# Folding the TensorE ring wait and the operand wait on `s_read` into one count per ring event, driven by a `SOURCE` table

A Trainium2 kernel in raw Bass, reviewed for correctness before it was run.

## The reference

~~~python
import numpy as np
import jax
import jax.numpy as jnp
def _softmax(x, axis=-1):
    return jax.nn.softmax(x, axis=axis)
def _gelu(x):
    return jax.nn.gelu(x, approximate=True)
def _silu(x):
    return jax.nn.silu(x)
def _sigmoid(x):
    return jax.nn.sigmoid(x)
def _layernorm(x, axis=-1, eps=1e-05):
    m = jnp.mean(x, axis=axis, keepdims=True)
    v = jnp.var(x, axis=axis, keepdims=True)
    return (x - m) / jnp.sqrt(v + eps)
def _scatter_add(tgt, idx, src, axis=0):
    return tgt.at[idx].add(src)
def _segment_sum(src, seg, n):
    return jax.ops.segment_sum(src, seg, n)
kernel_name = 'mk_lm_tower_d1_tok_ids256_r4_a6aacb'
def setup_inputs(seed: int=0):
    np.random.seed(seed)
    _w = jnp.asarray
    def _rec_inputs():
        import jax
        import jax.numpy as jnp
        _rk = jax.random.key(seed)
        x = jax.random.randint(jax.random.fold_in(_rk, 1), (4, 2048), 0, 99990, jnp.int32)
        itok_BS_0_99998 = jax.random.randint(jax.random.fold_in(_rk, 21), (4, 2048), 0, 99999, jnp.int32)
        return (x, itok_BS_0_99998)
    x, itok_BS_0_99998 = _rec_inputs()
    def _L0_tok_setup():
        import jax, jax.numpy as jnp
        import numpy as np
        NUM_EMBEDDINGS = 25000
        EMBED_DIM = 64
        BATCH, SEQ = (16, 1024)
        key = jax.random.key(seed)
        k1, k2, k3 = jax.random.split(key, 3)
        input_one = jax.random.randint(k1, (BATCH, SEQ), 0, NUM_EMBEDDINGS, dtype=jnp.int64 if jax.config.jax_enable_x64 else jnp.int32)
        input_two = jax.random.randint(k2, (BATCH, SEQ), 0, NUM_EMBEDDINGS, dtype=input_one.dtype)
        weight = jax.random.normal(k3, (NUM_EMBEDDINGS, EMBED_DIM), dtype=jnp.float32)
        return {'input_one': input_one, 'input_two': input_two, 'weight': weight}
    _L0_tok_all = _L0_tok_setup()
    _L0_tok_in = {k: v for k, v in _L0_tok_all.items() if k in ('weight',)}
    del _L0_tok_all
    def _L0_attn_setup():
        import jax, jax.numpy as jnp
        import numpy as np
        B, N, C, H = (4, 512, 64, 16)
        D = C // H
        key = jax.random.key(seed)
        k1, k2, k3 = jax.random.split(key, 3)
        x = jax.random.normal(k1, (B, N, C), dtype=jnp.float32)
        w_qkv = jax.random.normal(k2, (C, 3 * C), dtype=jnp.float32) * C ** (-0.5)
        b_qkv = jnp.zeros((3 * C,), dtype=jnp.float32)
        w_proj = jax.random.normal(k3, (C, C), dtype=jnp.float32) * C ** (-0.5)
        b_proj = jnp.zeros((C,), dtype=jnp.float32)
        return {'x': x, 'w_qkv': w_qkv, 'b_qkv': b_qkv, 'w_proj': w_proj, 'b_proj': b_proj}
    _L0_attn_all = _L0_attn_setup()
    _L0_attn_in = {k: v for k, v in _L0_attn_all.items() if k in ('w_qkv', 'b_qkv', 'w_proj', 'b_proj')}
    del _L0_attn_all
    def _L0_ffn_setup():
        import jax, jax.numpy as jnp
        import numpy as np
        NUM_EXPERTS = 8
        TOP_K = 2
        B, S, D = (8, 2048, 64)
        def _moe(tokens, router_w, w1, b1, w2, b2):
            N = tokens.shape[0]
            E = router_w.shape[0]
            logits = tokens.astype(jnp.float32) @ router_w.astype(jnp.float32).T
            probs = jax.nn.softmax(logits, axis=-1)
            rw, re = jax.lax.top_k(probs, TOP_K)
            if TOP_K > 1:
                rw = rw / jnp.maximum(rw.sum(-1, keepdims=True), 1e-12)
            rw = rw.astype(tokens.dtype)
            combine = jnp.zeros((N, E), tokens.dtype).at[jnp.arange(N)[:, None], re].set(rw)
            out = tokens
            for e in range(E):
                h = jax.nn.gelu(tokens @ w1[e] + b1[e], approximate=False)
                y = h @ w2[e] + b2[e]
                out = out + combine[:, e:e + 1] * y
            return out
        key = jax.random.key(seed)
        ks = jax.random.split(key, 4)
        scale = 1.0 / np.sqrt(D).astype(np.float32)
        return {'input_embeddings': jax.random.normal(ks[0], (B, S, D), jnp.float32), 'router_w': jax.random.normal(ks[1], (NUM_EXPERTS, D), jnp.float32) * scale, 'w1': jax.random.normal(ks[2], (NUM_EXPERTS, D, D), jnp.float32) * scale, 'b1': jnp.zeros((NUM_EXPERTS, D), jnp.float32), 'w2': jax.random.normal(ks[3], (NUM_EXPERTS, D, D), jnp.float32) * scale, 'b2': jnp.zeros((NUM_EXPERTS, D), jnp.float32)}
    _L0_ffn_all = _L0_ffn_setup()
    _L0_ffn_in = {k: v for k, v in _L0_ffn_all.items() if k in ('router_w', 'w1', 'b1', 'w2', 'b2')}
    del _L0_ffn_all
    return {'x': x, 'itok_BS_0_99998': itok_BS_0_99998, 'L0_tok_weight': _L0_tok_in['weight'], 'L0_attn_w_qkv': _L0_attn_in['w_qkv'], 'L0_attn_b_qkv': _L0_attn_in['b_qkv'], 'L0_attn_w_proj': _L0_attn_in['w_proj'], 'L0_attn_b_proj': _L0_attn_in['b_proj'], 'L0_ffn_router_w': _L0_ffn_in['router_w'], 'L0_ffn_w1': _L0_ffn_in['w1'], 'L0_ffn_b1': _L0_ffn_in['b1'], 'L0_ffn_w2': _L0_ffn_in['w2'], 'L0_ffn_b2': _L0_ffn_in['b2']}
def reference(x, itok_BS_0_99998, L0_tok_weight, L0_attn_w_qkv, L0_attn_b_qkv, L0_attn_w_proj, L0_attn_b_proj, L0_ffn_router_w, L0_ffn_w1, L0_ffn_b1, L0_ffn_w2, L0_ffn_b2):
    import jax
    import jax.numpy as jnp
    def _L0_tok_ref(input_one, input_two, weight):
        import jax, jax.numpy as jnp
        import numpy as np
        NUM_EMBEDDINGS = 25000
        EMBED_DIM = 64
        BATCH, SEQ = (16, 1024)
        e1 = weight[input_one]
        e2 = weight[input_two]
        same = (input_one == input_two)[..., None]
        return jnp.where(same, e1, e1 + e2)
    def _L0_attn_ref(x, w_qkv, b_qkv, w_proj, b_proj):
        import jax, jax.numpy as jnp
        import numpy as np
        B, N, C, H = (4, 512, 64, 16)
        D = C // H
        b, n, c = x.shape
        qkv = x @ w_qkv + b_qkv
        qkv = qkv.reshape(b, n, 3, H, D)
        q = jnp.transpose(qkv[:, :, 0], (0, 2, 1, 3))
        k = jnp.transpose(qkv[:, :, 1], (0, 2, 1, 3))
        v = jnp.transpose(qkv[:, :, 2], (0, 2, 1, 3))
        attn = jnp.einsum('bhqd,bhkd->bhqk', q, k)
        attn = jax.nn.softmax(attn, axis=-1)
        out = jnp.einsum('bhqk,bhkd->bhqd', attn, v)
        out = jnp.transpose(out, (0, 2, 1, 3)).reshape(b, n, c)
        return out @ w_proj + b_proj
    def _L0_ffn_ref(input_embeddings, router_w, w1, b1, w2, b2):
        import jax, jax.numpy as jnp
        import numpy as np
        NUM_EXPERTS = 8
        TOP_K = 2
        B, S, D = (8, 2048, 64)
        def _moe(tokens, router_w, w1, b1, w2, b2):
            N = tokens.shape[0]
            E = router_w.shape[0]
            logits = tokens.astype(jnp.float32) @ router_w.astype(jnp.float32).T
            probs = jax.nn.softmax(logits, axis=-1)
            rw, re = jax.lax.top_k(probs, TOP_K)
            if TOP_K > 1:
                rw = rw / jnp.maximum(rw.sum(-1, keepdims=True), 1e-12)
            rw = rw.astype(tokens.dtype)
            combine = jnp.zeros((N, E), tokens.dtype).at[jnp.arange(N)[:, None], re].set(rw)
            out = tokens
            for e in range(E):
                h = jax.nn.gelu(tokens @ w1[e] + b1[e], approximate=False)
                y = h @ w2[e] + b2[e]
                out = out + combine[:, e:e + 1] * y
            return out
        b, s, d = input_embeddings.shape
        tokens = input_embeddings.reshape(b * s, d)
        return _moe(tokens, router_w, w1, b1, w2, b2).reshape(b, s, d)
    h = _L0_tok_ref(x, itok_BS_0_99998, L0_tok_weight)
    h = h + _L0_attn_ref(_layernorm(h, axis=-1), L0_attn_w_qkv, L0_attn_b_qkv, L0_attn_w_proj, L0_attn_b_proj)
    h = h + _L0_ffn_ref(_layernorm(h, axis=-1), L0_ffn_router_w, L0_ffn_w1, L0_ffn_b1, L0_ffn_w2, L0_ffn_b2)
    return h
_drawn_inputs = setup_inputs
def setup_inputs(seed=0):
    import zlib
    import numpy as np
    out = dict(_drawn_inputs(seed))
    spreads = {'L0_attn_b_qkv': (0.0, 0.1),
     'L0_attn_b_proj': (0.0, 0.1),
     'L0_ffn_b1': (0.0, 0.425),
     'L0_ffn_b2': (0.0, 0.314)}
    factors = {}
    for name, (base, spread) in spreads.items():
        noise = np.random.default_rng([zlib.crc32(name.encode()), seed]).standard_normal(out[name].shape)
        drawn = base * np.exp(spread * noise) if base else spread * noise
        out[name] = jnp.asarray(drawn.astype(out[name].dtype))
    for name, factor in factors.items():
        out[name] = (out[name] * factor).astype(out[name].dtype)
    return out
~~~

## The kernel before

This version passed the check below.

Parts that the change does not touch are left out, as marked.

~~~python
from contextlib import ExitStack
import concourse.bass as bass
from concourse import mybir
from concourse.alu_op_type import AluOpType as ALU
ACT = mybir.ActivationFunctionType
AX = mybir.AxisListType
F32 = mybir.dt.float32
BF16 = mybir.dt.bfloat16
I32 = mybir.dt.int32
P = 128
VOCAB, C = 25000, 64
B, N = 4, 2048
H, D = 16, 4
E = 8
EPS = 1e-5
TILES = N // P
QUARTERS = 4
QT = TILES // QUARTERS
BLK = QT * P
BLOCKS = B * QUARTERS
GROUPS, HG = 4, 4
STRIP = 32
TERMS = [(0, 0), (0, 1), (0, 2), (1, 0), (1, 1), (2, 0)]
KROWS = D * len(TERMS)
PARTS = 3
STORES = 2 * len(TERMS)
UNITS = GROUPS
SLOTS = 32
BODY = UNITS * SLOTS
SCORES = 2 * BODY
CHUNKS = UNITS * TILES
LEAD = 10
PV_LAG = 5
PBUF = 4
VW = D + 1
SCORE_BANKS = 3
O_EVAC = 3
O_TURN = 8
M_TURN = 26
EMBED, LN1_SUM, LN1_VAR, TURN_X, QKV, STORE, GATHER = 0, 1, 4, 9, 13, 14, 20
TURN_A, PROJ, LN2_SUM, LN2_VAR, TURN_X2, ROUTER, NUMER, ROUTE, TURN_G = 12, 15, 16, 20, 28, 32, 34, 36, 44
UP, PICK0, PICK1, DOWN = 49, 52, 54, 59
RING_KINDS = ("max", "turn_o", "turn_m", "turn_x", "qkv", "turn_a", "proj", "turn_x2", "router",
              "turn_g", "up0", "up1", "pick0", "pick1", "down")
PRO = [(EMBED, "embed"), (LN1_SUM, "ln1_sum"), (LN1_VAR, "ln1_var"), (TURN_X, "turn_x"), (QKV, "qkv"),
       (STORE, "store"), (GATHER, "gather")]
MOE = [(TURN_A, "turn_a"), (PROJ, "proj"), (LN2_SUM, "ln2_sum"), (LN2_VAR, "ln2_var"),
       (TURN_X2, "turn_x2"), (ROUTER, "router"), (NUMER, "numer"), (ROUTE, "route"), (TURN_G, "turn_g"), (UP, "up0"),
       (UP, "up1"), (PICK0, "pick0"), (PICK1, "pick1"), (DOWN, "down")]
def events_of(first, last, pro, moe):
    out = []
    for r in range(BODY + (SLOTS if last else 0)):
        ahead = r + SLOTS + LEAD
        if not (last and ahead >= BODY):
            out.append((r, "max", ahead // SLOTS, ahead % SLOTS))
        u = r // SLOTS
        if r % SLOTS == O_TURN and not (first and u == 0) and u <= UNITS:
            out.append((r, "turn_o", u - 1, 0))
        if r % SLOTS == M_TURN and not (last and u + 1 >= UNITS):
            out.append((r, "turn_m", u + 1, 0))
        out += [(r, kind, 0, 0) for at, kind in PRO if pro and at == r]
        out += [(r, kind, 0, 0) for at, kind in MOE if moe and at == r]
    return out
class Part:
    def __init__(self, start, stop, events, at_ring, at_read, first=False, last=False):
        self.start, self.stop, self.events, self.first, self.last = start, stop, events, first, last
        self.at_ring, self.at_read = at_ring, at_read
        self.ring, self.read = [], []
        ring = read = 0
        for e in events:
            self.ring.append(ring)
            self.read.append(read)
            if e[1] in RING_KINDS:
                ring += 1
                read += e[1] not in ("up0", "up1")
        self.rings, self.reads = ring, read
    def ring_at(self, i, n):
        return self.counted(i, self.rings, self.at_ring + self.ring[n])
    def read_at(self, i, n):
        return self.counted(i, self.reads, self.at_read + self.read[n])
    def counted(self, i, each, at):
        return i * each + (at - self.start * each) if self.start != self.stop else at
    def find(self, kind, unit=0, item=0):
        for n, e in enumerate(self.events):
            if e[1:] == (kind, unit, item):
                return n
        raise KeyError((kind, unit, item))
    def after(self):
        turns = max(self.stop - self.start, 1)
        return self.at_ring + turns * self.rings, self.at_read + turns * self.reads
def plan():
    parts, at = [], (0, 0)
    def add(start, stop, events, **kw):
        nonlocal at
        parts.append(Part(start, stop, events, *at, **kw))
        at = parts[-1].after()
    add(0, QUARTERS, [(0, kind, 0, 0) for _, kind in PRO])
    head = [(n, "max", n // SLOTS, n % SLOTS) for n in range(SLOTS + LEAD)] + [(SLOTS + LEAD, "turn_m", 0, 0)]
    add(0, 0, head)
    add(0, 0, events_of(True, False, True, False), first=True)
    with_pro = BLOCKS - QUARTERS
    add(1, with_pro, events_of(False, False, True, True))
    add(with_pro, BLOCKS - 1, events_of(False, False, False, True))
    add(BLOCKS - 1, BLOCKS - 1, events_of(False, True, False, True), last=True)
    add(BLOCKS, BLOCKS, [(0, kind, 0, 0) for _, kind in MOE])
    for p in parts:
        assert p.stop - p.start <= 1 or p.rings % 2 == 0
    return parts
PROLOGUE, HEAD, *BODIES, TAIL = plan()
def run_bodies(eng, emit):
    for part in BODIES:
        if part.stop == part.start:
            emit(part, part.start)
        else:
            with eng.Fori(part.start, part.stop) as i:
                emit(part, i)
def run_prologue(eng, emit):
    emit(PROLOGUE, 0)
    with eng.Fori(1, QUARTERS) as x:
        emit(PROLOGUE, x)
def wait(eng, sem, value):
    if not isinstance(value, int) or value > 0:
        eng.wait_ge(sem, value)
def build(nc, x, itok, table, w_qkv, b_qkv, w_proj, b_proj, router_w, w1, b1, w2, b2, out):
    with ExitStack() as ctx:
        def sb(name, shape, dt=F32):
            return ctx.enter_context(nc.sbuf_tensor(name, shape, dt))
        def sem(name):
            return ctx.enter_context(nc.semaphore(name))
        q_rows = nc.dram_tensor("q_rows", (BLOCKS, GROUPS, P, BLK), BF16, kind="Internal").ap()
        k_rows = nc.dram_tensor("k_rows", (B, GROUPS, P, N), BF16, kind="Internal").ap()
        ps = ctx.enter_context(nc.psum_tensor("ps", [P, 8, 512], F32))
        SCORE, OBANK = 4, 7
        ident = sb("ident", [P, P])
        ident16 = sb("ident16", [P, P], BF16)
        wqkv = sb("wqkv", [C + 1, 3 * C])
        wproj = sb("wproj", [C + 1, C])
        wroute = sb("wroute", [C, E])
        w1s = sb("w1s", [C + 1, E * C])
        w2s = sb("w2s", [P, E // 2, C])
        b2s = sb("b2s", [PARTS * E, C])
        b2r = sb("b2r", [PARTS * E, C])
        b2p = sb("b2p", [PARTS * E, PARTS, C], BF16)
        pick = sb("pick", [PARTS * E, E // 2, P], BF16)
        minus_half = sb("minus_half", [P, QT])
        order = sb("order", [P, E])
        ids = sb("ids", [P, 2, B * TILES], I32)
        idsf = sb("idsf", [P, 2, B * TILES])
        negf = sb("negf", [P, 2, B * TILES])
        rows = sb("rows", [P, 2, B * TILES + QT], I32)
        differ_i = sb("differ_i", [P, B * TILES], I32)
        differ = sb("differ", [P, B * TILES])
        hid = sb("hid", [P, B * TILES, C])
        v_all = sb("v_all", [P, BLOCKS, QT, H * VW])
        row_now = sb("row_now", [P, 2, QT], I32)
        emb = sb("emb", [P, 2, QT, C])
        h0 = sb("h0", [P, QT, C])
        ln = [{k: sb(f"ln{n}_{k}", [P, QT] if k in ("sum", "var", "y", "t") else [P, QT, C])
               for k in ("sum", "var", "y", "t", "xc", "sq", "xn")} for n in (1, 2)]
        xT = sb("xT", [C + 1, BLK])
        part = sb("part", [P, PARTS, BLK], BF16)
        rest = sb("rest", [P, BLK])
        k_slot = sb("k_slot", [P, GROUPS, HG, N], BF16)
        q_slot = sb("q_slot", [P, UNITS, BLK], BF16)
        v_slot = sb("v_slot", [P, GROUPS, TILES, HG * VW])
        q_full = sb("q_full", [P, 2, BLK], BF16)
        prob = sb("prob", [P, PBUF, HG, BLK])
        half_max = sb("half_max", [P, 2, QT * HG])
        neg_max = sb("neg_max", [P, QT, HG])
        rest_max = sb("rest_max", [P, QT, HG])
        m_cols = sb("m_cols", [P, QT, P], BF16)
        o_rows = sb("o_rows", [P, BLK])
        recip = sb("recip", [P, QT, HG])
        attn = sb("attn", [P, QT, C])
        aT = sb("aT", [C + 1, BLK])
        h1 = sb("h1", [P, QT, C])
        x2T = sb("x2T", [C + 1, BLK])
        logits = sb("logits", [P, QT, E])
        top = sb("top", [P, QT])
        pr = sb("pr", [P, QT, E])
        gate = sb("gate", [P, QT, E])
        hot = sb("hot", [P, QT, E])
        g_rest = sb("g_rest", [P, QT, E])
        g_cols = sb("g_cols", [P, QT, PARTS * E], BF16)
        gT = sb("gT", [PARTS * E, BLK], BF16)
        act_h = sb("act_h", [P, 2, 2, BLK])
        gated = sb("gated", [P, E // 2, BLK])
        res = sb("res", [P, QT, C])
        s_passed = sem("waits_passed")
        s_zeroed = sem("pool_zeroed")
        s_const = sem("constants_ready")
        s_w = sem("weights_loaded")
        s_b2 = sem("b2_steps")
        s_ones = sem("token_ones_ready")
        s_kzero = sem("key_slots_zero")
        s_kones = sem("key_strips_one")
        s_opsum = sem("output_bank_zeroed")
        s_ids = sem("ids_loaded")
        s_idstep = sem("id_steps")
        s_row = sem("rows_ready")
        s_rownow = sem("row_now_ready")
        s_gather = sem("gathered")
        s_mask = sem("second_masked")
        s_emb = sem("embedded")
        s_hid = sem("hidden_kept")
        s_sum = [sem(f"ln{n}_sum_ready") for n in (1, 2)]
        s_sq = [sem(f"ln{n}_squares_ready") for n in (1, 2)]
# ... lines 208 to 218 left out
        s_fill = sem("ring_filled")
        s_read = sem("ring_read")
        s_neg = sem("neg_max_ready")
        s_pmax = sem("max_steps")
# ... lines 223 to 249 left out
        def turn_of(p, i, kind):
            if kind in [k for _, k in MOE]:
                return i - 1
            return i if p is PROLOGUE else i + QUARTERS
        LNP_STEPS, VAR_STEPS, ROUTE_STEPS, MAX_STEPS = 7, 1, 19, 3
        @block.sync
        def _(sp):
# ... lines 257 to 300 left out
            def body(p, i):
                if any(e[1] == "store" for e in p.events):
                    store_rows(i + QUARTERS)
                    wait(sp, s_store, (i + QUARTERS + 1) * (16 * STORES))
                for u in range(UNITS if not p.last else 0):
                    wait(sp, s_exp, i * SCORES + (u + 1) * 2 * SLOTS)
                    load_q(u, i + 1)
                    load_k(u, i + 1)
                    if u == 1 and not p.first:
                        store_out(i - 1)
                if p.last:
# ... lines 312 to 321 left out
        def _(pool):
# ... lines 323 to 404 left out
            def side(p, i, kind):
# ... lines 406 to 410 left out
                elif kind == "ln1_var":
                    ln_scale(0, k)
                elif kind == "qkv":
                    split_qk(k)
                elif kind == "ln2_sum":
# ... lines 416 to 440 left out
            def prologue(p, xb):
                for _, kind, _, _ in p.events:
                    side(p, xb, kind)
                    if kind == "ln1_var":
                        gather(xb + 1)
            run_prologue(pool, prologue)
            pool.wait_ge(s_read, HEAD.at_read)
            for g in range(GROUPS):
                copy_v(g, 0)
            split_max(0, 0)
            def body(p, i):
                n_turn = {e[2]: n for n, e in enumerate(p.events) if e[1] == "turn_m"}
                for n, (r, kind, unit, item) in enumerate(p.events):
                    if kind == "max" and item == SLOTS - 1:
                        if unit - 1 in n_turn:
                            turned = p.ring_at(i, n_turn[unit - 1]) + 1
                        elif p.first:
                            turned = HEAD.at_ring + HEAD.rings
                        else:
                            left = BODY - (SLOTS * (UNITS - 1) + M_TURN) - 1
                            turned = p.ring_at(i, 0) - left
# ... lines 462 to 464 left out
                    side(p, i, kind)
                    if kind == "max" and r % SLOTS == 12 and item is not None:
                        g = r // SLOTS - 1
                        if g >= 0 and not p.last and g < UNITS - 1:
                            wait(pool, s_pv, i * CHUNKS + (g + 1) * TILES)
                            copy_v(g, i + 1)
                        if g == -1 and not p.first:
                            wait(pool, s_pv, i * CHUNKS)
                            copy_v(UNITS - 1, i)
            run_bodies(pool, body)
            for _, kind, _, _ in TAIL.events:
                side(TAIL, BLOCKS, kind)
            pool.wait_ge(s_gather, (BLOCKS + 1) * 2 * QT * 16)
        @block.vector
        def _(dve):
# ... lines 480 to 518 left out
                step(nc.vector.tensor_tensor(hot[:], lg, wide(top[:]), ALU.is_equal))
                step(nc.vector.tensor_tensor(hot[:], hot[:], by_order, ALU.mult))
                step(nc.vector.tensor_reduce(top[:], hot[:], AX.X, ALU.max))
                step(nc.vector.tensor_tensor(hot[:], by_order, wide(top[:]), ALU.is_equal))
                step(nc.vector.tensor_tensor(g, g, hot[:], ALU.add))
                step(nc.vector.tensor_tensor(g, g, pr[:], ALU.mult))
                step(nc.vector.reduce_sum(top[:], g, AX.X))
                step(nc.vector.tensor_scalar(top[:], top[:], 1e-12, None, ALU.max))
                step(nc.vector.reciprocal(top[:], top[:]))
                assert n[0] + 2 == ROUTE_STEPS
                nc.vector.tensor_tensor(g, g, wide(top[:]), ALU.mult).then_inc(s_gate, 1)
            def by_tile(bank, width):
                return ps[:, bank, 0:QT * width].rearrange("p (t c) -> p t c", c=width)
            def event(p, i, n):
                r, kind, unit, item = p.events[n]
                k = turn_of(p, i, kind)
                use = p.at_ring + p.ring[n]
                bank = 2 * (use % 2)
                done = p.read_at(i, n) + 1
                if kind in RING_KINDS and kind not in ("up0", "up1"):
                    wait(dve, s_fill, p.ring_at(i, n) + 1)
                if kind == "max":
                    q, j, h = item // 8, (item // 2) % HG, item % 2
                    if item == 0:
                        wait(dve, s_neg, i * UNITS + unit)
                    nc.vector.tensor_reduce(half_max[:, h, HG * q + j:HG * q + j + 1], ps[:, bank:bank + 2, :],
                                            AX.XY, ALU.max, negate=True).then_inc(s_read, 1)
                    if item == SLOTS - 1:
                        wait(dve, s_read, done)
                        wait(dve, s_mcols, i * UNITS + unit)
                        nc.vector.tensor_tensor(flat(neg_max[:]), half_max[:, 0, :], half_max[:, 1, :],
                                                ALU.min).then_inc(s_neg, 1)
                elif kind == "turn_m":
                    if not (p is HEAD or p.first and unit < 2):
                        wait(dve, s_exp, i * SCORES + (unit - 1) * 2 * SLOTS)
                    nc.vector.tensor_tensor(q_full[:, unit % 2, :], ps[:, bank, :], q_slot[:, unit % UNITS, :],
                                            ALU.add).then_inc(s_read, 1)
                elif kind == "turn_o":
                    ot = ps[:, bank, :].rearrange("p (q j r) -> p q j r", q=QT, r=STRIP)
                    wait(dve, s_read, done - 1)
                    nc.vector.reciprocal(recip[:], ot[:, :, :, D]).then_inc(s_rec, 1)
                    wait(dve, s_rec, i * UNITS + unit + 1)
                    g = unit % UNITS
                    dst = attn[:, :, g * HG * D:(g + 1) * HG * D].rearrange("p q (j d) -> p q j d", d=D)
                    nc.vector.tensor_tensor(dst, ot[:, :, :, 0:D],
                                            recip[:].unsqueeze(3).to_broadcast([P, QT, HG, D]),
                                            ALU.mult).then_inc(s_read, 1)
                elif kind == "ln1_sum":
                    wait(dve, s_emb, k + 1)
                    stand_alone(dve)
                    ln_sum(0, h0, k)
                elif kind == "ln1_var":
                    ln_var(0, k)
                elif kind == "turn_x":
                    nc.vector.tensor_copy(xT[0:C, :], ps[0:C, bank, :]).then_inc(s_read, 1)
                elif kind == "qkv":
                    wait(dve, s_store, k * (16 * STORES))
                    nc.vector.tensor_copy(part[:, 0, :], ps[:, bank, :]).then_inc(s_hi, 1)
                    wait(dve, s_hi, k + 1)
                    nc.vector.tensor_tensor(rest[:], ps[:, bank, :], part[:, 0, :], ALU.subtract)\
                        .then_inc(s_rest, 1)
                    dst = v_all[:, bass.ds(k, 1), :, :].rearrange("p a t (h w) -> p (a t h) w", w=VW)
                    nc.vector.tensor_copy(dst[:, :, 0:D], ps[:, bank + 1, 0:QT * C]
                                          .rearrange("p (h d) -> p h d", d=D)).then_inc(s_read, 1)
                elif kind == "turn_a":
                    nc.vector.tensor_copy(aT[0:C, :], ps[0:C, bank, :]).then_inc(s_read, 1)
                elif kind == "proj":
                    nc.vector.tensor_tensor(h1[:], by_tile(bank, C), hid[:, bass.ds(k * QT, QT), :], ALU.add)\
                        .then_inc(s_read, 1)
                elif kind == "ln2_sum":
                    wait(dve, s_read, done - 1)
                    stand_alone(dve)
                    ln_sum(1, h1, k)
                elif kind == "ln2_var":
                    ln_var(1, k)
                elif kind == "turn_x2":
                    nc.vector.tensor_copy(x2T[0:C, :], ps[0:C, bank, :]).then_inc(s_read, 1)
                elif kind == "router":
                    nc.vector.tensor_copy(logits[:], by_tile(bank, E)).then_inc(s_read, 1)
                    wait(dve, s_read, done)
                    step, _ = link(dve, s_route, k * ROUTE_STEPS)
                    stand_alone(dve)
                    step(nc.vector.tensor_reduce(top[:], logits[:], AX.X, ALU.max))
                    step(nc.vector.tensor_tensor(logits[:], logits[:], wide(top[:]), ALU.subtract))
                elif kind == "route":
                    route(k)
                elif kind == "turn_g":
                    nc.vector.tensor_copy(gT[:], ps[0:PARTS * E, bank, :]).then_inc(s_read, 1)
                elif kind in ("pick0", "pick1"):
                    a = int(kind[-1])
                    wait(dve, s_gelu, k * 2 + a + 1)
                    nc.vector.tensor_tensor(gated[:, 2 * a:2 * a + 2, :], ps[:, bank:bank + 2, :],
                                            act_h[:, a, :, :], ALU.mult).then_inc(s_read, 1)
                elif kind == "down":
                    wait(dve, s_free, (k + 1) * 16)
                    nc.vector.tensor_tensor(res[:], by_tile(bank, C), h1[:], ALU.add).then_inc(s_read, 1)
                    wait(dve, s_read, done)
                    nc.vector.tensor_tensor(res[:], res[:], ln[1]["xn"][:], ALU.add).then_inc(s_res, 1)
            def run(p, i):
                for n in range(len(p.events)):
                    event(p, i, n)
            run_prologue(dve, run)
            run(HEAD, 0)
            run_bodies(dve, run)
            run(TAIL, BLOCKS)
        @block.scalar
        def _(act):
            act.wait_ge(s_kzero, 1)
            for j in range(HG):
                strip = k_slot[STRIP * j:STRIP * j + STRIP, :, j, :]
                nc.scalar.activation(strip, strip, ACT.Copy, bias=1.0).then_inc(s_kones, 1)
            def side(p, i, n):
                r, kind, unit, item = p.events[n]
                k = turn_of(p, i, kind)
                bank = 2 * ((p.at_ring + p.ring[n]) % 2)
                if kind == "numer":
                    wait(act, s_route, k * ROUTE_STEPS + 2)
                    nc.scalar.activation(pr[:], logits[:], ACT.Exp).then_inc(s_pex, 1)
                elif kind in ("up0", "up1"):
                    wait(act, s_fill, p.ring_at(i, n) + 1)
                    nc.scalar.activation(act_h[:, int(kind[-1]), :, :], ps[:, bank:bank + 2, :], ACT.Gelu)\
                        .then_inc(s_gelu, 1)
            def body(p, i):
                turned = {e[2]: n for n, e in enumerate(p.events) if e[1] == "turn_o"}
                for r in range(BODY + (O_EVAC + 1 if p.last else 0)):
                    for blk in (2 * r, 2 * r + 1) if r < BODY else ():
                        kc, j = blk // HG, blk % HG
                        wait(act, s_score, i * SCORES + blk + 1)
                        if j == 0 and not (p.first and kc < PBUF):
                            wait(act, s_pv, i * CHUNKS + kc - PBUF + 1)
                        nc.scalar.activation(prob[:, kc % PBUF, j, :], ps[:, SCORE + blk % SCORE_BANKS, :],
                                             ACT.Exp).then_inc(s_exp, 1)
                    if r % SLOTS == O_EVAC and not (p.first and r < SLOTS):
                        u = r // SLOTS - 1
                        wait(act, s_pv, i * CHUNKS + TILES * (u + 1))
                        if u - 1 in turned:
                            wait(act, s_fill, p.ring_at(i, turned[u - 1]) + 1)
                        elif u < 0:
                            since = BODY - ((UNITS - 1) * SLOTS + O_TURN)
                            wait(act, s_fill, p.ring_at(i, 0) - since)
                        nc.scalar.activation(o_rows[:], ps[:, OBANK, :], ACT.Copy).then_inc(s_orow, 1)
                    for n, e in enumerate(p.events):
                        if e[0] == r:
                            side(p, i, n)
            run_bodies(act, body)
            for n in range(len(TAIL.events)):
                side(TAIL, BLOCKS, n)
        @block.tensor
        def _(pe):
            pe.wait_ge(s_w, 16 * 11)
            pe.wait_ge(s_const, 4 + 2 + 2 * PARTS)
            pe.wait_ge(s_b2, 5)
            pe.wait_ge(s_ones, 4)
            pe.wait_ge(s_opsum, 1)
            def tiles(bank, rows_, width=P):
                return [ps[0:rows_, bank, width * t:width * t + width] for t in range(QT)]
            def fill(p, i, n):
                r, kind, unit, item = p.events[n]
                k = turn_of(p, i, kind)
                bank = 2 * ((p.at_ring + p.ring[n]) % 2)
                def after(kind_):
                    wait(pe, s_read, p.read_at(i, p.find(kind_)) + 1)
                if kind == "max":
                    q, j, h = item // 8, (item // 2) % HG, item % 2
                    u = unit % UNITS
                    if item == 0:
                        wait(pe, s_qload[u], (i + unit // UNITS + 1) * (16 * HG))
                        wait(pe, s_kload[u], (i + unit // UNITS + 1) * (16 * HG))
                    for c in range(2):
                        key = (2 * h + c) * 512
                        ins = nc.tensor.matmul(ps[:, bank + c, :], q_slot[:, u, P * q:P * q + P],
                                               k_slot[:, u, j, key:key + 512], start=True, stop=True)
                elif kind == "turn_m":
                    wait(pe, s_mcols, i * UNITS + unit + 1)
                    for t, o in enumerate(tiles(bank, P)):
                        ins = nc.tensor.matmul(o, m_cols[:, t, :], ident16[:], start=True, stop=True)
                elif kind == "turn_o":
                    wait(pe, s_orow, i * UNITS + unit + 1)
                    stand_alone(pe)
                    for t, o in enumerate(tiles(bank, P)):
                        ins = nc.tensor.transpose(o, o_rows[:, P * t:P * t + P], ident[:])
                elif kind in ("turn_x", "turn_a", "turn_x2"):
                    if kind == "turn_a":
                        src = attn
                        wait(pe, s_read, p.read_at(i, p.find("turn_o", -1) if p is not TAIL else 0)
                             + (p is not TAIL))
                    else:
                        w = int(kind == "turn_x2")
                        src = ln[w]["xn"]
                        wait(pe, s_xn[w], k + 1)
                    stand_alone(pe)
                    for t, o in enumerate(tiles(bank, C)):
                        ins = nc.tensor.transpose(o, src[:, t, :], ident[:])
                elif kind == "qkv":
                    after("turn_x")
                    nc.tensor.matmul(ps[:, bank, :], wqkv[:, 0:2 * C], xT[:], start=True, stop=True)
                    for t, o in enumerate(tiles(bank + 1, P, C)):
                        ins = nc.tensor.matmul(o, xT[:, P * t:P * t + P], wqkv[:, 2 * C:3 * C],
                                               start=True, stop=True)
                elif kind == "proj":
                    after("turn_a")
                    for t, o in enumerate(tiles(bank, P, C)):
                        ins = nc.tensor.matmul(o, aT[:, P * t:P * t + P], wproj[:], start=True, stop=True)
                elif kind == "router":
                    after("turn_x2")
                    for t, o in enumerate(tiles(bank, P, E)):
                        ins = nc.tensor.matmul(o, x2T[0:C, P * t:P * t + P], wroute[:], start=True, stop=True)
                elif kind == "turn_g":
                    wait(pe, s_gcols, k + 1)
                    for t, o in enumerate(tiles(bank, PARTS * E)):
                        ins = nc.tensor.matmul(o, g_cols[:, t, :], ident16[:], start=True, stop=True)
                elif kind in ("up0", "up1"):
                    for c in range(2):
                        e = 2 * int(kind[-1]) + c
                        ins = nc.tensor.matmul(ps[:, bank + c, :], w1s[:, P * e:P * e + P], x2T[:],
                                               start=True, stop=True)
                elif kind in ("pick0", "pick1"):
                    after("turn_g")
                    for c in range(2):
                        ins = nc.tensor.matmul(ps[:, bank + c, :], pick[:, 2 * int(kind[-1]) + c, :], gT[:],
                                               start=True, stop=True)
                else:
                    after("pick1")
                    for t, o in enumerate(tiles(bank, P, C)):
                        for e in range(E // 2):
                            nc.tensor.matmul(o, gated[:, e, P * t:P * t + P], w2s[:, e, :],
                                             start=(e == 0), stop=False)
                        for n_ in range(PARTS):
                            ins = nc.tensor.matmul(o, gT[:, P * t:P * t + P], b2p[:, n_, :],
                                                   start=False, stop=(n_ == PARTS - 1))
                return ins
            def event(p, i, n):
                if p.events[n][1] not in RING_KINDS:
                    return
                uses = [m for m in range(n) if p.events[m][1] in RING_KINDS]
                if uses:
                    wait(pe, s_read, p.read_at(i, uses[-1]))
                else:
                    wait(pe, s_read, p.read_at(i, n) - 1)
                if len(uses) > 1 and p.events[uses[-2]][1] in ("up0", "up1"):
                    wait(pe, s_gelu, turn_of(p, i, "up0") * 2 + int(p.events[uses[-2]][1][-1]) + 1)
                fill(p, i, n).then_inc(s_fill, 1)
            def run(p, i):
                for n in range(len(p.events)):
                    event(p, i, n)
            run_prologue(pe, run)
            pe.wait_ge(s_kones, HG)
            run(HEAD, 0)
            def scores(p, i, r):
                unit = r // SLOTS
                if r % SLOTS == 0:
                    if unit >= 1:
                        wait(pe, s_read, p.read_at(i, p.find("turn_m", unit)) + 1)
                    elif p.first:
                        wait(pe, s_read, HEAD.at_read + HEAD.reads)
                    else:
                        wait(pe, s_read, p.read_at(i, 0) - (SLOTS - 1 - M_TURN))
                for blk in (2 * r, 2 * r + 1):
                    kc, j = blk // HG, blk % HG
                    if blk >= SCORE_BANKS:
                        wait(pe, s_exp, i * SCORES + blk - SCORE_BANKS + 1)
                    elif not p.first:
                        left = next(m for m in range(SCORES) if (SCORES - 1 - m) % SCORE_BANKS == blk)
                        wait(pe, s_exp, i * SCORES - left)
                    key = P * (kc % TILES)
                    nc.tensor.matmul(ps[:, SCORE + blk % SCORE_BANKS, :], k_slot[:, unit, j, key:key + P],
                                     q_full[:, unit % 2, :], start=True, stop=True).then_inc(s_score, 1)
            def values(p, i, k):
                unit, kc = k // TILES % UNITS, k % TILES
                wait(pe, s_exp, i * SCORES + HG * (k + 1))
                if kc == 0:
                    if not (p.first and k == 0):
                        wait(pe, s_orow, i * UNITS + unit)
                    wait(pe, s_vload[unit], i + 1)
                for j in range(HG):
                    lo = STRIP * j
                    ins = nc.tensor.matmul(ps[lo:lo + VW, OBANK, :], v_slot[:, unit, kc, VW * j:VW * j + VW],
                                           prob[:, k % PBUF, j, :], start=(kc == 0), stop=(kc == TILES - 1),
                                           tile_position=(0, lo))
                ins.then_inc(s_pv, 1)
            def body(p, i):
                for r in range(BODY + (SLOTS if p.last else 0)):
                    for n, e in enumerate(p.events):
                        if e[0] == r:
                            event(p, i, n)
                    if r < BODY:
                        scores(p, i, r)
                    k = (r - PV_LAG) // 2
                    if (r - PV_LAG) % 2 == 0 and not (p.first and k < 0) and k < CHUNKS:
                        values(p, i, k)
            run_bodies(pe, body)
            run(TAIL, BLOCKS)
_INS = ["x", "itok_BS_0_99998", "L0_tok_weight", "L0_attn_w_qkv", "L0_attn_b_qkv", "L0_attn_w_proj",
        "L0_attn_b_proj", "L0_ffn_router_w", "L0_ffn_w1", "L0_ffn_b1", "L0_ffn_w2", "L0_ffn_b2"]
def kernel(**inputs):
    import numpy as np
    import concourse.bacc as bacc
    from concourse.bass_utils import run_bass_kernel_spmd
    nc = bacc.Bacc("TRN2", target_bir_lowering=False, num_devices=1)
    arrays, args = {}, []
    for name in _INS:
        a = np.ascontiguousarray(inputs[name])
        arrays[f"in_{name}"] = a
        args.append(nc.dram_tensor(f"in_{name}", a.shape, mybir.dt.from_np(a.dtype), kind="ExternalInput").ap())
    out = nc.dram_tensor("out", (B, N, C), F32, kind="ExternalOutput").ap()
    build(nc, *args, out)
    r = run_bass_kernel_spmd(nc, [arrays], core_ids=[0])
    return r.results[0]["out"]
~~~

## The change

Before the change, TensorE waited on `s_read` twice for many ring events: once in `event` to get its PSUM slot back, and once in `fill` for the SBUF operand that VectorE copies out of an earlier ring event. Both waits read the same monotone counter, so the larger count implies the smaller. The change names each event's producer in a `SOURCE` table, computes that larger count in `event`, and issues a single wait. This removes sequencer instructions from the busiest queue and leaves the schedule as it was.

~~~diff
--- before.py
+++ after.py
@@ -43,8 +43,10 @@
 RING_KINDS = ("max", "turn_o", "turn_m", "turn_x", "qkv", "turn_a", "proj", "turn_x2", "router",
               "turn_g", "up0", "up1", "pick0", "pick1", "down")
 PRO = [(EMBED, "embed"), (LN1_SUM, "ln1_sum"), (LN1_VAR, "ln1_var"), (TURN_X, "turn_x"), (QKV, "qkv"),
        (STORE, "store"), (GATHER, "gather")]
+SOURCE = {"qkv": ("turn_x", 0), "turn_a": ("turn_o", -1), "proj": ("turn_a", 0), "router": ("turn_x2", 0),
+          "pick0": ("turn_g", 0), "pick1": ("turn_g", 0), "down": ("pick1", 0)}
 MOE = [(TURN_A, "turn_a"), (PROJ, "proj"), (LN2_SUM, "ln2_sum"), (LN2_VAR, "ln2_var"),
        (TURN_X2, "turn_x2"), (ROUTER, "router"), (NUMER, "numer"), (ROUTE, "route"), (TURN_G, "turn_g"), (UP, "up0"),
        (UP, "up1"), (PICK0, "pick0"), (PICK1, "pick1"), (DOWN, "down")]
 def events_of(first, last, pro, moe):
@@ -675,10 +677,8 @@
             def fill(p, i, n):
                 r, kind, unit, item = p.events[n]
                 k = turn_of(p, i, kind)
                 bank = 2 * ((p.at_ring + p.ring[n]) % 2)
-                def after(kind_):
-                    wait(pe, s_read, p.read_at(i, p.find(kind_)) + 1)
                 if kind == "max":
                     q, j, h = item // 8, (item // 2) % HG, item % 2
                     u = unit % UNITS
                     if item == 0:
@@ -699,29 +699,24 @@
                         ins = nc.tensor.transpose(o, o_rows[:, P * t:P * t + P], ident[:])
                 elif kind in ("turn_x", "turn_a", "turn_x2"):
                     if kind == "turn_a":
                         src = attn
-                        wait(pe, s_read, p.read_at(i, p.find("turn_o", -1) if p is not TAIL else 0)
-                             + (p is not TAIL))
                     else:
                         w = int(kind == "turn_x2")
                         src = ln[w]["xn"]
                         wait(pe, s_xn[w], k + 1)
                     stand_alone(pe)
                     for t, o in enumerate(tiles(bank, C)):
                         ins = nc.tensor.transpose(o, src[:, t, :], ident[:])
                 elif kind == "qkv":
-                    after("turn_x")
                     nc.tensor.matmul(ps[:, bank, :], wqkv[:, 0:2 * C], xT[:], start=True, stop=True)
                     for t, o in enumerate(tiles(bank + 1, P, C)):
                         ins = nc.tensor.matmul(o, xT[:, P * t:P * t + P], wqkv[:, 2 * C:3 * C],
                                                start=True, stop=True)
                 elif kind == "proj":
-                    after("turn_a")
                     for t, o in enumerate(tiles(bank, P, C)):
                         ins = nc.tensor.matmul(o, aT[:, P * t:P * t + P], wproj[:], start=True, stop=True)
                 elif kind == "router":
-                    after("turn_x2")
                     for t, o in enumerate(tiles(bank, P, E)):
                         ins = nc.tensor.matmul(o, x2T[0:C, P * t:P * t + P], wroute[:], start=True, stop=True)
                 elif kind == "turn_g":
                     wait(pe, s_gcols, k + 1)
@@ -732,14 +727,12 @@
                         e = 2 * int(kind[-1]) + c
                         ins = nc.tensor.matmul(ps[:, bank + c, :], w1s[:, P * e:P * e + P], x2T[:],
                                                start=True, stop=True)
                 elif kind in ("pick0", "pick1"):
-                    after("turn_g")
                     for c in range(2):
                         ins = nc.tensor.matmul(ps[:, bank + c, :], pick[:, 2 * int(kind[-1]) + c, :], gT[:],
                                                start=True, stop=True)
                 else:
-                    after("pick1")
                     for t, o in enumerate(tiles(bank, P, C)):
                         for e in range(E // 2):
                             nc.tensor.matmul(o, gated[:, e, P * t:P * t + P], w2s[:, e, :],
                                              start=(e == 0), stop=False)
@@ -750,12 +743,15 @@
             def event(p, i, n):
                 if p.events[n][1] not in RING_KINDS:
                     return
                 uses = [m for m in range(n) if p.events[m][1] in RING_KINDS]
-                if uses:
-                    wait(pe, s_read, p.read_at(i, uses[-1]))
-                else:
-                    wait(pe, s_read, p.read_at(i, n) - 1)
+                count = p.read_at(i, uses[-1]) if uses else p.read_at(i, n) - 1
+                source = SOURCE.get(p.events[n][1])
+                if source and (source[0] != "turn_o" or p is not TAIL):
+                    m = p.find(*source)
+                    if not uses or m >= uses[-1]:
+                        count = p.read_at(i, m) + 1
+                wait(pe, s_read, count)
                 if len(uses) > 1 and p.events[uses[-2]][1] in ("up0", "up1"):
                     wait(pe, s_gelu, turn_of(p, i, "up0") * 2 + int(p.events[uses[-2]][1][-1]) + 1)
                 fill(p, i, n).then_inc(s_fill, 1)
             def run(p, i):
~~~

## The check

The check is the build for the chip, then a run in the instruction-level simulator with its race detector on. The run must end, and the outputs must be finite and agree with the reference within bounds. The ways it can end:

A. it passes
B. a data race: two accesses to the same memory (SBUF, PSUM or DRAM) that nothing orders, a PSUM bank conflict among them
C. a semaphore race: a wait that different increments can meet, or an increment or clear that is not ordered with a wait and can change what the wait sees
D. deadlock or hang: instructions wait on each other for ever, whether the build finds the cycle, the simulator stops, or the run times out
E. NaN or inf turns up in an output or on the way
F. wrong values: finite, but they differ from the reference by more than the check allows
G. a read of memory that was never written or still holds another tile's data, or an access out of bounds
H. the build refuses the kernel: no space, an operand or instruction that the hardware rules do not allow, or a check of the builder such as low-precision accumulation
I. the chip stops the program with an error

## The review, before the run

Only TensorE's waits on `s_read` change. That semaphore is incremented by VectorE alone, one per ring event except `up0` and `up1`, in queue order. Waiting for the larger of two counts is therefore sound, and the question is whether every event still gets the larger one.

**General rule.** `uses[-1]` is the previous ring event, so `p.read_at(i, uses[-1])` counts all reads before it. This frees the slot of `uses[-2]`. If the source `m` lies before `uses[-1]`, that count already includes the read of `m`, since no source is an `up` event. If `m == uses[-1]`, the code takes `read_at(i, m) + 1`. Both cases are right.

**Prologue.** `qkv` follows `turn_x` directly, so `m == uses[-1]` and the count is the old one. `turn_x` has no source and keeps `read_at - 1`. Safe.

**Loop bodies.** A `max` event stands at the same round before each MOE event, through r = 85 even in the last body. `turn_a` at r = 12 has `turn_o` unit -1 at r = 8, with `max` events between, so the ring count covers it. `proj`, `router`, `pick0`, `pick1` and `down` are covered alike. `find` cannot raise: every body with MOE events has `turn_o` -1. Safe.

**Tail, later events.**
- `proj`, `router` and `down` have their source as `uses[-1]`, which gives +1.
- `pick0` has `uses[-1]` = `up1`, and `read_at(up1)` includes `turn_g`.
- `pick1` uses `read_at(pick0)`, which also includes `turn_g`.
- The `s_gelu` waits for the `up` slots are unchanged.

All of these are safe.

**Tail, first event.** `turn_a` is event 0 of `TAIL`, so `uses` is empty and the count starts as `p.read_at(i, n) - 1`. The guard `source[0] != "turn_o" or p is not TAIL` is false here, so no source count replaces it. The old `fill` had a special case: `p.find("turn_o", -1) if p is not TAIL else 0`, plus `(p is not TAIL)`. In the tail that waited for `p.read_at(i, 0)`, which is every read before the tail. The new code waits for one fewer.

In numbers, reads per part are:
- prologue 4 × 2 = 8
- head 43
- first body 128 + 3 + 4 + 2 = 137
- eleven turns of 146 = 1606
- three turns of 144 = 432
- last body 86 `max` + 5 `turn_o` + 3 `turn_m` + 8 MOE = 102

`TAIL.at_read` is 2328, so the old wait was for 2328 and the new one is for 2327. Read 2327 is `turn_o` unit 2 at r = 104. Read 2328 is `turn_o` unit 3 at r = 136, the last ring event of the last body.

That last event is the one that matters. On VectorE it runs a reciprocal, waits on `s_rec`, then writes `attn[:, :, 48:64]` with the `tensor_tensor` that carries `.then_inc(s_read, 1)`. The tail's `turn_a` runs `nc.tensor.transpose(o, src[:, t, :], ident[:])` on all 64 columns of `attn`.

No visible edge replaces the lost one. After r = 136 TensorE has no ring event, score or value matmul left; its last value chunk, k = 63, is at r = 131. `stand_alone(pe)` takes only the engine and names no read count. As the Trainium skill's "Trainium Architecture — The Big Picture" page says, engines run in parallel and synchronise only through semaphores. TensorE can go from the `turn_o` transposes straight into `turn_a` while VectorE is still evacuating that `turn_o` bank and writing `attn`.

The PSUM side holds: `turn_a` takes the other slot, and 2327 covers its previous reader. The hazard is in SBUF, TensorE's read of `attn` against VectorE's write. Without a detector, block 15 would probably project head group 3 from block 14's values, finite but wrong. The race detector should report the unordered pair first. It is not a hang, since a lower count is easier to meet. Shapes, dtypes and PSUM flags are untouched.

The least trustworthy place is the `p is not TAIL` guard combined with the `- 1` branch.

A 3%, B 90%, C 1%, D 1%, E 0.5%, F 3%, G 1%, H 0.3%, I 0.2%

Forecast: B

## The result

The version failed with a data race.

~~~text
RaceCondition: Single-core race (core 0)
WRITE(attn) without proper synchronization with prior op READ(attn) which is PE instruction #13785, but this WRITE is only synchronized with PE instructions through #13784.
Prior Instruction I-14891 :  PE Matmult out=[dt.float32@ps_set:[[4096, 64], [1, 128]]] in=[dt.float32@ident_set:[[128, 128], [1, 128]], dt.float32@attn_set:[[256, 128], [1, 64]]] start_tensor_calc=True stop_tensor_calc=True is_transpose=True tile_size=(128, 64) tile_position=(0, 0) 
Current Instruction I-3976 : DVE TensorTensor wait:S[recip_ready]>=64 out=[dt.float32@attn_set+48:[[256, 128], [64, 4], [1, 16]]] in=[dt.float32@ps_set+1024:[[4096, 128], [32, 16], [1, 4]], dt.float32@recip_set:[[16, 128], [1, 16], [0, 4]]] op=AluOpType.mult  update:S[ring_read]++1
~~~

## The repair

A later version passed the same check. Against the failing version:

~~~diff
--- before.py
+++ after.py
@@ -740,19 +740,21 @@
                             ins = nc.tensor.matmul(o, gT[:, P * t:P * t + P], b2p[:, n_, :],
                                                    start=False, stop=(n_ == PARTS - 1))
                 return ins
             def event(p, i, n):
                 if p.events[n][1] not in RING_KINDS:
                     return
                 uses = [m for m in range(n) if p.events[m][1] in RING_KINDS]
                 count = p.read_at(i, uses[-1]) if uses else p.read_at(i, n) - 1
                 source = SOURCE.get(p.events[n][1])
-                if source and (source[0] != "turn_o" or p is not TAIL):
+                if source and source[0] == "turn_o" and p is TAIL:
+                    count = p.at_read
+                elif source:
                     m = p.find(*source)
                     if not uses or m >= uses[-1]:
                         count = p.read_at(i, m) + 1
                 wait(pe, s_read, count)
                 if len(uses) > 1 and p.events[uses[-2]][1] in ("up0", "up1"):
                     wait(pe, s_gelu, turn_of(p, i, "up0") * 2 + int(p.events[uses[-2]][1][-1]) + 1)
                 fill(p, i, n).then_inc(s_fill, 1)
             def run(p, i):
                 for n in range(len(p.events)):
~~~

## Why

The fault is one missing count on `s_read`, at the first event of `TAIL`.

**The wait that was lost.** In the passing kernel, `fill` for `turn_a` waited for `p.read_at(i, p.find("turn_o", -1) if p is not TAIL else 0) + (p is not TAIL)`. In the tail this is `TAIL.at_read`, every read made before the tail. The change deleted that wait and moved operand counts into `event`. There the guard `if source and (source[0] != "turn_o" or p is not TAIL):` skips the source of `turn_a` in the tail. `turn_a` is event 0, so `uses` is empty and the count stays at `p.read_at(i, n) - 1`. That value only frees the PSUM slot.

**The numbers.** Reads before the tail are 8 + 43 + 137 + 11 × 146 + 3 × 144 + 102 = 2328. The new wait asks for 2327. Read 2328 belongs to the last ring event of the last body, `turn_o` unit 3. Its increment sits on the `tensor_tensor` that writes `attn`, so 2327 says nothing about that write.

**How the message comes about.** The VectorE instruction waits for `S[recip_ready]>=64`. The code gives `i * UNITS + unit + 1` = 15 × 4 + 3 + 1 = 64, which is `turn_o` unit 3 of block 15. Its output `attn_set+48` is head group 3, columns 48 to 63.

The ring counts agree. `TAIL.at_ring` is 8 + 43 + 137 + 11 × 148 + 3 × 146 + 104 = 2358, so `turn_a` fills bank 0 and the `turn_o` before it, ring use 2357, fills bank 2. The message shows the transpose writing `ps_set` at offset 0 and VectorE reading `ps_set+1024`, which is bank 2.

VectorE waited on `s_fill` for the `turn_o` fill. This fits "only synchronized with PE instructions through #13784", and the transpose that reads `attn` is #13785, the next one. In the simulator the read came before the write, and nothing ordered the two.

**The repair.** These lines remove the fault:

`if source and source[0] == "turn_o" and p is TAIL:`
`count = p.at_read`

They restore 2328. The awaited increment is carried by the `attn` write itself, so this is a true order and not a silenced check. It is also the count that the passing kernel used. The `elif source:` branch covers exactly the cases that the old guard let through, so the other events keep the counts they had in the failing version.

**Not settled.** The result shows this one report and no outputs, so it does not show which values would have reached the output. The body of `stand_alone` is not printed, but the report shows that it did not order this pair.

## On a chip

The fault would be a real hazard on a chip: TensorE could transpose `attn` before VectorE has written columns 48 to 63 for block 15, and those columns would still hold block 14's head group 3, or a mixture. This rests on the code and on the Trainium skill's "Trainium Architecture — The Big Picture", which states that engines run in parallel, are ordered only by semaphores, and that unsynchronised access to one memory is a real hazard. No chip run is shown, and whether the values come out wrong would depend on timing.

## The review in hindsight

The review was right, in both the cause and the letter. The deciding step was to treat the first event of `TAIL` as its own case: "In the tail that waited for `p.read_at(i, 0)`, which is every read before the tail. The new code waits for one fewer."

It then counted the reads to 2328, named read 2328 as `turn_o` unit 3 of the last body, and noted that its increment is the one on the `attn` write. The tool's `S[recip_ready]>=64` and `attn_set+48` match that instruction.

It also closed off a rescue by other edges. It checked that TensorE has no ring event, score or value matmul left in the last body after r = 136 and that the PSUM slot itself was safe, which left `attn` in SBUF as the hazard. The text of `stand_alone` is left out above, and the review said only that it takes the engine and names no count.

## What to carry to other kernels

When two waits on one counter are merged into their maximum, work out both old counts for every event, and above all for the first event of each part, where the part's own list of earlier uses is empty. A wait that frees a buffer slot may be one less than the wait that makes an operand ready, so the slot wait cannot be assumed to cover the operand. A special case in the old code, such as `if p is not TAIL else 0`, carries a count of its own. Excluding that case from a new table must leave the count somewhere else.
